# A change to a kernel

A Trainium2 kernel in raw Bass. Each change is traced through the code before it is run; then its result is given, and at the end why.

## The inputs

The reference program's inputs, by name, type and shape:

~~~text
L0_attn_hidden_states: float32 [16, 512, 128]
L0_attn_c_attn_w: float32 [128, 384]
L0_attn_c_attn_b: float32 [384]
L0_attn_c_proj_w: float32 [128, 128]
L0_attn_c_proj_b: float32 [128]
L0_ffn_k0: bool [256, 512]
L0_ffn_k1: bool [512, 512]
L0_ffn_k2: bool [512, 128]
L0_ffn_s0: float32 []
L0_ffn_s1: float32 []
L0_ffn_s2: float32 []
~~~

## The kernel

This version passes the check below. Parts that the changes do not touch are left out, as marked.

~~~python
from contextlib import ExitStack
import concourse.bass as bass
from concourse import mybir
F32 = mybir.dt.float32
F32R = mybir.dt.float32r
BF16 = mybir.dt.bfloat16
ALU = mybir.AluOpType
ACT = mybir.ActivationFunctionType
AX = mybir.AxisListType
HEADS = 16
FOCUS = 1.6
EPS = 1e-5
NEG = -3.0e38
PLACES = (
    ("ffn1_0", -2, (0, 4), (0, 4)),
    ("ffn1_1", -2, (0, 4), (0, 4)),
    ("ffn1_2", -2, (0, 6), (0, 6)),
    ("v", 1, (0, 7), (0, 8)),
    ("ffn1_3", -2, (0, 9), (0, 9)),
    ("xT", 2, (0, 9), (0, 9)),
    ("tok_0", -1, (1, 1), (1, 1)),
    ("tok_1", -1, (1, 2), (1, 2)),
    ("tok_2", -1, (1, 2), (1, 3)),
    ("negmax1", 0, (1, 3), (1, 4)),
    ("tok_3", -1, (1, 5), (1, 5)),
    ("q", 2, (1, 5), (1, 5)),
    ("k", 2, (1, 6), (1, 6)),
    ("ffn2T", -2, (1, 8), (2, 0)),
    ("ffn2", -2, (2, 2), (2, 3)),
    ("attnT", -1, (2, 3), (2, 3)),
    ("proj", -1, (2, 6), (2, 6)),
    ("x1T", -1, (3, 2), (3, 2)),
    ("negmax0", 1, (3, 3), (3, 4)),
# ... lines 34 to 36 left out
    ("ffn0_3", -1, (3, 9), (3, 9)),
)
BANK_USES = tuple((what, batch) for what, batch, _, _ in PLACES)
FFN2_STEPS = ((1, 8), (1, 8), (1, 9), (1, 9))
HIGH_STEPS = {"ffn1_0": (0, 4), "ffn1_1": (0, 5), "ffn1_2": (0, 7), "ffn1_3": (1, 3),
              "x1T": (3, 3), "ffn0_0": (3, 5), "ffn0_1": (3, 6), "ffn0_2": (3, 9), "ffn0_3": (3, 9)}
MIDDLE_STEP = (2, 2)
NEGMAX_SPLIT = (((3, 0), (3, 0), (3, 1), (3, 2)), ((1, 0), (1, 0), (1, 1), (1, 2)))
NEGMAX_ROWS = ((3, 5), (1, 5))
LN_VAR = ((2, 7), (2, 3))
LN_OUT = (((3, 0), (3, 0), (3, 0), (3, 0)), ((2, 7), (2, 7), (2, 7), (2, 7)))
SUM_STEPS = (1, 3, 5, 7)
SUMS_OUT = 9
UNROLL = 2
class At:
    def __init__(self, c, reg=None):
        self.c, self.reg = c, reg
    def __add__(self, k):
        return At(self.c + k, self.reg)
    def times(self, per, plus=0):
        k = self.c * per + plus
        return k if self.reg is None else self.reg * (UNROLL * per) + k
    @property
    def parity(self):
        return self.c % 2
def block_kernel(nc, x, w_qkv, b_qkv, w_proj, b_proj, k0, k1, k2, s0, s1, s2, out):
    B, S, D = x.shape
    H, R = HEADS, D // HEADS
    P = 128
    T = S // P
    F = k0.shape[1]
    FT = F // P
    SCALE = float(R) ** -0.5
    G = 4
    STEPS = 10
    HALF = H // 2
    MAX_RING = 3
    QK_ROWS, MAX_ROW = 72, 72
    ALL_ROWS = MAX_ROW + 3
    FIRST, LAST = -2, B + 1
    LOOP = (3, B - 3)
    assert (D, H, T, FT, R) == (128, 16, 4, 4, 8) and (LOOP[1] - LOOP[0]) % UNROLL == 0
    def live(b):
        return b.reg is not None or 0 <= b.c < B
    USES = len(BANK_USES)
# ... lines 82 to 85 left out
    def use(n, what):
        before = [d for w, d in BANK_USES[:[w for w, _ in BANK_USES].index(what)]]
        if n.reg is None:
            i = used_before[n.c] + sum(0 <= n.c + d < B for d in before)
            return i % 2, i // 2 + 1
        i = used_before[LOOP[0]] + USES * (n.c - LOOP[0]) + len(before)
        return i % 2, n.reg * (UNROLL * USES // 2) + (i // 2 + 1)
    def use_of(b, what):
        return use(b + -dict(BANK_USES)[what], what)
    with ExitStack() as ctx:
        def sb(name, shape, dt=F32):
            return ctx.enter_context(nc.sbuf_tensor(name, shape, dt))
        def sem(name):
            return ctx.enter_context(nc.semaphore(name))
        score_ps = ctx.enter_context(nc.psum_tensor("score_ps", [P, 2, S], F32))
        max_ps = ctx.enter_context(nc.psum_tensor("max_ps", [P, MAX_RING, S], F32))
        av_ps = ctx.enter_context(nc.psum_tensor("av_ps", [P, S], F32))
        bank_ps = ctx.enter_context(nc.psum_tensor("bank_ps", [P, 2, S], F32))
# ... lines 104 to 107 left out
        minus_half = sb("minus_half", [P, T])
        one = sb("one", [1, P])
        exp_one = sb("exp_one", [1, 1])
        wc = sb("wc", [P, 3 * D])
        wqk = sb("wqk", [P, 2, P])
        wp = sb("wp", [P, D])
        ones_bf = sb("ones_bf", [3, S], BF16)
        bqk = sb("bqk", [P, 2])
        bv = sb("bv", [P, D])
        bp = sb("bp", [P, D])
        scales = sb("scales", [P, 3])
        scales2 = sb("scales2", [P, 3])
        w0 = sb("w0", [P, F], F32R)
        w1 = sb("w1", [P, FT, F], F32R)
        w2 = sb("w2", [P, FT, D], F32R)
        stack = [sb(f"stack{i}", [P, H, 2, S], BF16) for i in range(2)]
        x_in = sb("x_in", [P, T, D])
        x_res = sb("x_res", [P, T, D])
        xT = sb("xT", [P, S])
        qk = sb("qk", [P, 2, S])
        parts = sb("parts", [P, 6, S], BF16)
        vaug = [sb(f"vaug{i}", [P, T, H, R + 1]) for i in range(2)]
        negmax = sb("negmax", [P, 2, T, HALF])
        negmax_rest = sb("negmax_rest", [P, 2, T, HALF])
        negmax_parts = sb("negmax_parts", [P, 2, T, 3, HALF], BF16)
        negmaxT = sb("negmaxT", [3 * HALF, 2, S], BF16)
        e = [sb(f"e{i}", [P, STEPS, S]) for i in range(2)]
        avT = sb("avT", [P, G, S])
        recip = sb("recip", [P, 2, H])
        attn = sb("attn", [P, T, D])
        attnT = sb("attnT", [P, S])
        res1 = sb("res1", [P, T, D])
        x1 = sb("x1", [P, T, D])
        stats = sb("stats", [P, 2, T, 6])
        moments = sb("moments", [P, 2, T, 2])
        var_eps = sb("var_eps", [P, 2, T])
        rstd = sb("rstd", [P, 2, T])
        neg_mean = sb("neg_mean", [P, 2, T])
        shift = sb("shift", [P, 2, T])
# ... lines 147 to 150 left out
        h_lo = [sb(f"h{i}_lo", [P, FT, S], F32R) for i in range(2)]
        res2 = sb("res2", [P, T, D])
        raw0 = e[0][:, 0:2, :].rearrange("p a s -> p (a s)").bitcast(mybir.dt.uint8)[:, 0:2 * F]
        raw1 = e[0][:, 2:4, :].rearrange("p a s -> p (a s)").bitcast(mybir.dt.uint8)[:, 0:FT * F]
        raw2 = e[0][:, 4:5, :].rearrange("p a s -> p (a s)").bitcast(mybir.dt.uint8)[:, 0:FT * D]
        w0_half = e[0][:, 5, :]
        w_loaded = sem("w_loaded")
        ffn_loaded = sem("ffn_loaded")
        consts_step = sem("consts_step")
        consts_ready = sem("consts_ready")
        ones_in = [sem(f"ones{i}_in") for i in range(2)]
        setup_step = sem("setup_step")
        x_loaded = sem("x_loaded")
        xres_loaded = sem("xres_loaded")
        xres_biased = sem("xres_biased")
        bank_full = [sem(f"bank{i}_full") for i in range(2)]
        bank_free = [sem(f"bank{i}_free") for i in range(2)]
        split_step = sem("split_step")
        stacked = [sem(f"stacked{i}") for i in range(2)]
        v_ready = sem("v_ready")
        max_scored = sem("max_scored")
        max_taken = sem("max_taken")
        negmax_step = sem("negmax_step")
        negmax_in = [sem(f"negmax_in{i}") for i in range(2)]
        scored = sem("scored")
# ... lines 176 to 188 left out
        def run(eng, iteration):
            for n in range(FIRST, LOOP[0]):
                iteration(At(n))
            with eng.Fori(0, (LOOP[1] - LOOP[0]) // UNROLL) as i:
                for u in range(UNROLL):
                    iteration(At(LOOP[0] + u, i))
            for n in range(LOOP[1], LAST + 1):
                iteration(At(n))
        def wait_full(eng, u):
            eng.wait_ge(bank_full[u[0]], u[1])
        def wait_free(eng, u):
            eng.wait_ge(bank_free[u[0]], u[1])
        def apart(eng):
            eng.nop(nofuse=True)
        def ahead(n, g):
            return (n, 3) if g == 0 else (n + 1, g + -1)
        def last_batch(b):
            return b.reg is None and b.c == B - 1
        def full_slot(b, k):
            return (b.c * 9 + k) % 2
        @block.sync
        def _(sp):
# ... lines 211 to 226 left out
                         k2.rearrange("(a p) n -> p a n", p=P)).then_inc(ffn_loaded, 16)
            for i, s in enumerate((s0, s1, s2)):
                sp.dma_start(scales[:, i:i + 1], s.partition_broadcast(P)).then_inc(ffn_loaded, 16)
            sp.wait_ge(consts_ready, 1)
            for i in range(2):
                sp.dma_start(stack[i][MAX_ROW:ALL_ROWS, :, 1, :],
                             ones_bf[:].unsqueeze(1).broadcast_to([3, H, S])).then_inc(ones_in[i], 16)
            def stack_half(b, half, levels=(0, 1, 2)):
                for a in range(3):
                    for c in range(3):
                        row = R * (3 * a + c)
                        if max(a, c) in levels:
                            src = parts[64 * half:64 * half + 64, c:3 + a + 1:3 + a - c, :]
                            sp.dma_start(stack[b.parity][row:row + R, HALF * half:HALF * half + HALF, :, :],
                                         src).then_inc(stacked[half], 16)
            def store(b):
                sp.wait_ge(ln_step[1], b.times(4, 4))
                sp.dma_start(out_tok[b.times(1)], res2[:]).then_inc(stored, 16)
            def later_half(n):
                b = n + 1
                if not live(b) or (b.reg is None and b.c == 0):
                    return
                sp.wait_ge(split_step, b.times(3, 3))
                apart(sp)
                if live(n + -1):
                    sp.wait_ge(scored, (n + -1).times(G * STEPS, 4 * STEPS))
                stack_half(b, 1)
            def earlier_half(n):
# ... lines 255 to 257 left out
                if b.reg is None and b.c == 0:
                    wait_free(sp, use_of(b, "q"))
                    wait_free(sp, use_of(b, "k"))
                    stack_half(b, 0, levels=(0,))
                    sp.wait_ge(split_step, 2)
                    stack_half(b, 0, levels=(1,))
                    sp.wait_ge(split_step, 3)
                    stack_half(b, 0, levels=(2,))
                    stack_half(b, 1)
                    return
                sp.wait_ge(split_step, b.times(3, 3))
                apart(sp)
                if live(n):
# ... lines 271 to 288 left out
        def _(pool):
            step = 0
            for t, v in ((ident, 0.0), (ident_bf, 0.0), (future_bf, 0.0), (mult, FOCUS)):
                nc.gpsimd.memset(t[:], v).then_inc(consts_step, 1)
                step += 1
            nc.gpsimd.memset(minus_half[:], -0.5).then_inc(consts_step, 1)
            nc.gpsimd.memset(one[:], 1.0).then_inc(consts_step, 1)
            nc.gpsimd.memset(ones_bf[:], 1.0).then_inc(consts_step, 1)
            step += 3
            pool.wait_ge(consts_step, step)
            for t in (ident, ident_bf):
                nc.gpsimd.affine_select(out=t[:], in_=t[:], compare_op=ALU.not_equal, fill=1.0, base=0,
                                        pattern=[[-1, P]], channel_multiplier=1).then_inc(consts_step, 1)
            nc.gpsimd.affine_select(out=future_bf[:], in_=future_bf[:], compare_op=ALU.is_ge, fill=NEG, base=0,
                                    pattern=[[1, P]], channel_multiplier=-1).then_inc(consts_step, 1)
            first_end = max(1, S // 3)
            second_end = max(first_end + 1, 2 * S // 3)
            step += 3
            for h, base, sign in ((0, first_end - 1, -1), (1, -first_end, 1), (2, -second_end, 1),
                                  (1, second_end - 1, -1)):
                pool.wait_ge(consts_step, step)
                nc.gpsimd.affine_select(out=mult[:, :, h:h + 1], in_=mult[:, :, h:h + 1], compare_op=ALU.is_ge,
                                        fill=1.0, base=base, pattern=[[sign * P, T], [0, 1]],
                                        channel_multiplier=sign).then_inc(consts_step, 1)
                step += 1
            pool.wait_ge(consts_step, step)
            nc.gpsimd.memset(recip[:], 1.0).then_inc(consts_ready, 1)
            pool.wait_ge(consts_ready, 1)
            def split(b, k):
                if k == 0:
                    wait_free(pool, use_of(b, "q"))
                    wait_free(pool, use_of(b, "k"))
                else:
                    pool.wait_ge(split_step, b.times(3, k))
                if k == 0:
                    ins = nc.gpsimd.tensor_tensor(qk[:], qk[:], parts[:, 0:4:3, :], ALU.subtract)
                else:
                    ins = nc.gpsimd.tensor_tensor(parts[:, 2:6:3, :], qk[:], parts[:, 1:5:3, :], ALU.subtract)
                ins.then_inc(split_step, 1)
            def mask(n, g, k):
                buf = e[g % 2]
                if k == 0:
                    after, blocks = 4, (buf[:, 0:4, 0:P],)
                elif k == 1:
                    after, blocks = 8, (buf[:, 4:8, 0:P], buf[:, 4:8, 3 * P:S])
                else:
                    halves = buf[:, 8:10, :].rearrange("p h (a c) -> p (h a) c", c=2 * P)
                    after, blocks = 10, (halves[:, :, 0:P],)
                pool.wait_ge(exped, n.times(G * STEPS, STEPS * g + after))
                apart(pool)
                for ap in blocks:
                    last = nc.gpsimd.affine_select(out=ap, in_=ap, compare_op=ALU.is_ge, fill=0.0, base=0,
                                                   pattern=[[0, 4], [1, P]], channel_multiplier=-1)
                last.then_inc(masked, 1)
            def low_part(b, layer, m):
                k = 1 + FT * layer + m
                pool.wait_ge(hi_ready, b.times(9, k + 1))
                nc.gpsimd.tensor_tensor(h_lo[layer][:, m, :], full[:, full_slot(b, k), :],
                                        h_hi[layer][:, m, :].bitcast(F32), ALU.subtract).then_inc(split_ready, 1)
            def rstd_of(b, i):
                pool.wait_ge(ln_step[i], b.times(4, 3))
                nc.gpsimd.tensor_tensor(rstd[:, i, :], var_eps[:, i, :], minus_half[:],
                                        ALU.pow).then_inc(rstd_ready[i], 1)
                pool.wait_ge(rstd_ready[i], b.times(2, 1))
                nc.gpsimd.tensor_tensor(shift[:, i, :], neg_mean[:, i, :], rstd[:, i, :],
                                        ALU.mult).then_inc(rstd_ready[i], 1)
            def iteration(n):
                def low(layer, m):
                    b = n + (-2 if layer else -1)
                    if live(b) and not last_batch(b):
                        low_part(b, layer, m)
                def bias_residual():
                    b = n + -1
                    if live(b):
                        pool.wait_ge(xres_loaded, b.times(16, 16))
                        nc.gpsimd.tensor_tensor(x_res[:], x_res[:], bp[:].unsqueeze(1).broadcast_to([P, T, D]),
                                                ALU.add).then_inc(xres_biased, 1)
                def split_qk(k):
                    b = n + 2
                    if live(b) and not (b.reg is None and b.c == 0):
                        split(b, k)
                def rstd_of_layer(i):
                    b = n + (-2 if i else -1)
                    if live(b):
                        rstd_of(b, i)
                def masks(g, k):
                    if live(n):
                        mask(n, g, k)
                masks(0, 0)
                low(1, 0)
                low(1, 1)
                masks(0, 1)
                low(1, 2)
                masks(0, 2)
                low(1, 3)
                masks(1, 0)
                bias_residual()
                masks(1, 1)
                split_qk(0)
                masks(1, 2)
                rstd_of_layer(1)
                split_qk(2)
                masks(2, 0)
                rstd_of_layer(0)
                masks(2, 1)
                masks(2, 2)
                masks(3, 0)
                low(0, 0)
# ... lines 397 to 404 left out
        def _(act):
            act.wait_ge(consts_ready, 1)
            nc.scalar.activation(exp_one[:], one[0:1, 0:1], ACT.Exp)
            act.wait_ge(w_loaded, 16 * 8)
            def take(u, out_ap, func, **kw):
                wait_full(act, u)
                nc.scalar.activation(out_ap, bank_ps[:, u[0], :], func, **kw).then_inc(bank_free[u[0]], 1)
            def exp(n, g, t):
                act.wait_ge(scored, n.times(G * STEPS, STEPS * g + t + 1))
                if n.reg is None and n.c == 0 and g == 0 and t == 0:
                    act.wait_ge(setup_step, 8)
                if t == 0 and not (n.reg is None and n.c * G + g < 2):
                    act.wait_ge(summed, n.times(G, g - 1))
                nc.scalar.activation(e[g % 2][:, t, :], score_ps[:, t % 2, :], ACT.Exp,
                                     scale=SCALE).then_inc(exped, 1)
            def sums_out(b, g):
                act.wait_ge(summed, b.times(G, g + 1))
                if g == 0 and (b.reg is not None or b.c > 0):
                    wait_full(act, use_of(b + -1, "tok_3"))
                nc.scalar.activation(avT[:, g, :], av_ps[:], ACT.Copy).then_inc(av_out, 1)
            def activation_out(b, k, what, func, **kw):
                if b.reg is not None or b.c * 9 + k >= 2:
                    act.wait_ge(split_ready, b.times(9, k - 1))
                take(use_of(b, what), full[:, full_slot(b, k), :], func, **kw)
            def layernorm_out(b, i, t, src, dst):
                if t == 0:
                    act.wait_ge(rstd_ready[i], b.times(2, 2))
                ins = nc.scalar.activation(dst[:, t, :], src[:, t, :], ACT.Identity,
                                           scale=rstd[:, i, t:t + 1], bias=shift[:, i, t:t + 1])
                if t == T - 1:
                    ins.then_inc(ln_step[i], 1)
            def negmax_rows(b, half):
                wait_free(act, use_of(b, f"negmax{half}"))
                nc.scalar.dma_start(stack[b.parity][MAX_ROW:ALL_ROWS, HALF * half:HALF * half + HALF, 0, :],
                                    negmaxT[:, half, :]).then_inc(negmax_in[half], 16)
            def iteration(n):
                for g in range(G):
                    for t in range(STEPS):
                        if live(n):
                            exp(n, g, t)
                        if (g, t) == NEGMAX_ROWS[0] and live(n + 1):
                            negmax_rows(n + 1, 0)
                        if (g, t) == NEGMAX_ROWS[1] and live(n):
                            negmax_rows(n, 1)
                        for i in range(T):
                            if (g, t) == LN_OUT[0][i] and live(n + -1):
                                layernorm_out(n + -1, 0, i, res1, x1)
                            if (g, t) == LN_OUT[1][i] and live(n + -2):
                                layernorm_out(n + -2, 1, i, res2, res2)
                        if t == SUMS_OUT:
                            if g == 0 and live(n + -1):
                                sums_out(n + -1, 3)
                            if g > 0 and live(n):
                                sums_out(n, g - 1)
                        for what, d, _, step in PLACES:
# ... lines 460 to 464 left out
                            if what == "xT":
                                if live(n + 1):
                                    wait_full(act, use_of(n + 1, "v"))
                                take(use_of(b, what), xT[:], ACT.Copy)
                            if what in ("q", "k"):
                                i = "qk".index(what)
                                if i == 0 and (b.reg is not None or b.c > 0):
                                    for half in range(2):
                                        act.wait_ge(stacked[half], b.times(9 * 16))
                                u = use_of(b, what)
                                wait_full(act, u)
                                nc.scalar.activation(parts[:, 3 * i, :], bank_ps[:, u[0], :], ACT.Identity,
                                                     bias=bqk[:, i:i + 1])
                                take(u, qk[:, i, :], ACT.Identity, bias=bqk[:, i:i + 1])
                            if what == "ffn2T":
                                take(use_of(b, what), attnT[:], ACT.Identity, scale=scales2[:, 2:3])
                            if what == "attnT":
                                take(use_of(b, what), attnT[:], ACT.Copy)
                            if what == "x1T":
                                activation_out(b, 0, what, ACT.Copy)
                            if what[:4] == "ffn0":
                                activation_out(b, 1 + int(what[5]), what, ACT.Relu, scale=scales[:, 0:1])
                        if (g, t) == MIDDLE_STEP and live(n + 2):
                            act.wait_ge(split_step, (n + 2).times(3, 1))
                            nc.scalar.activation(parts[:, 1:5:3, :], qk[:], ACT.Copy).then_inc(split_step, 1)
            run(act, iteration)
        @block.vector
        def _(dve):
            nc.vector.memset(av_ps[:], 0.0).then_inc(setup_step, 1)
            for i in range(2):
                nc.vector.memset(vaug[i][:, :, :, R:R + 1], 1.0).then_inc(setup_step, 1)
# ... lines 496 to 508 left out
            dve.wait_ge(ffn_loaded, 16 * 6)
            nc.vector.tensor_scalar(scales2[:], scales[:], 2.0, None, ALU.mult).then_inc(setup_step, 1)
            nc.vector.tensor_scalar(w0_half, raw0[:, F:2 * F], -2.0, None, ALU.mult).then_inc(setup_step, 1)
            dve.wait_ge(setup_step, 7)
            nc.vector.scalar_tensor_tensor(w0[:], raw0[:, 0:F], 2.0, w0_half, ALU.mult, ALU.add)
            nc.vector.tensor_scalar(w1[:].rearrange("p a n -> p (a n)"), raw1, 2.0, -1.0, ALU.mult, ALU.add)
            nc.vector.tensor_scalar(w2[:].rearrange("p a n -> p (a n)"), raw2, 2.0, -1.0, ALU.mult,
                                    ALU.add).then_inc(setup_step, 1)
            wait_free(dve, use_of(At(0), "q"))
            wait_free(dve, use_of(At(0), "k"))
            nc.vector.tensor_tensor(qk[:], qk[:], parts[:, 0:4:3, :], ALU.subtract).then_inc(split_step, 1)
            dve.wait_ge(split_step, 2)
            nc.vector.tensor_tensor(parts[:, 2:6:3, :], qk[:], parts[:, 1:5:3, :],
                                    ALU.subtract).then_inc(split_step, 1)
            def take_max(b, g, t):
                buf = max_ps[:, (STEPS * g + t) % MAX_RING, :]
                half, h = g // 2, G * (g % 2)
                dve.wait_ge(max_scored, b.times(G * STEPS, STEPS * g + t + 1))
                if t < 4:
                    ins = nc.vector.reduce_max(negmax[:, half, 3, h + t:h + t + 1], buf, AX.X, negate=True)
                elif t < 8:
                    i = h + t - 4
                    nc.vector.reduce_max(negmax[:, half, 2, i:i + 1], buf[:, 0:3 * P], AX.X, negate=True)
                    ins = nc.vector.reduce_max(negmax[:, half, 0, i:i + 1], buf[:, 3 * P:S], AX.X, negate=True)
                else:
                    i = h + 2 * (t - 8)
                    ins = nc.vector.reduce_max(negmax[:, half, 1, i:i + 2],
                                               buf.rearrange("p (h k) -> p h k", h=2), AX.X, negate=True)
                ins.then_inc(max_taken, 1)
            def split_negmax(b, half, k):
                m, r = negmax[:, half], negmax_rest[:, half]
# ... lines 540 to 550 left out
                else:
                    ins = nc.vector.tensor_tensor(lo, r, mid, ALU.subtract)
                ins.then_inc(negmax_step, 1)
            def take_negmaxT(b, half):
                u = use_of(b, f"negmax{half}")
                wait_full(dve, u)
                if b.reg is not None or b.c > 0:
                    dve.wait_ge(negmax_in[half], b.times(16))
                src = bank_ps[0:3 * HALF, u[0], :].bitcast(BF16)[:, 0:S]
                nc.vector.tensor_copy(negmaxT[:, half, :], src).then_inc(bank_free[u[0]], 1)
            def take_v(b):
                u = use_of(b, "v")
                wait_full(dve, u)
                va = vaug[b.parity]
                if b.reg is not None or b.c > 1:
                    dve.wait_ge(summed, b.times(G, -G))
                nc.vector.tensor_tensor(va[:, :, :, 0:R], bank_ps[:, u[0], :].rearrange("p (t h r) -> p t h r", t=T, r=R),
                                        bv[:].rearrange("p (h r) -> p h r", r=R).unsqueeze(1).broadcast_to([P, T, H, R]),
                                        ALU.add).then_inc(bank_free[u[0]], 1)
                wait_free(dve, u)
                nc.vector.tensor_tensor(va[:, :, 0:3, 0:R], va[:, :, 0:3, 0:R],
                                        mult[:].unsqueeze(3).broadcast_to([P, T, 3, R]), ALU.mult).then_inc(v_ready, 1)
            def normalise(b, t):
                u = use_of(b, f"tok_{t}")
                wait_full(dve, u)
                src = bank_ps[:, u[0], :].rearrange("p (h c) -> p h c", c=32)
                nc.vector.reciprocal(recip[:, t % 2, :].unsqueeze(2), src[:, :, R:R + 1]).then_inc(recip_ready, 1)
                dve.wait_ge(recip_ready, b.times(T, t + 1))
                nc.vector.tensor_tensor(attn[:, t, :].rearrange("p (h r) -> p h r", r=R), src[:, :, 0:R],
                                        recip[:, t % 2, :].unsqueeze(2).broadcast_to([P, H, R]),
                                        ALU.mult).then_inc(bank_free[u[0]], 1)
            def layernorm_stats(i, src, u):
                wait_free(dve, u)
                for t in range(T):
                    ins = nc.vector.bn_stats(stats[:, i, t, :], src[:, t, :])
                ins.then_inc(ln_step[i], 1)
            def layernorm_var(b, i):
                dve.wait_ge(ln_step[i], b.times(4, 1))
                apart(dve)
                for t in range(T):
                    ins = nc.vector.bn_aggr(moments[:, i, t, :], stats[:, i, t, :])
                ins.then_inc(ln_step[i], 1)
                dve.wait_ge(ln_step[i], b.times(4, 2))
                nc.vector.tensor_scalar(neg_mean[:, i, :].unsqueeze(2), moments[:, i, :, 0:1], -1.0, None, ALU.mult)
                nc.vector.tensor_scalar(var_eps[:, i, :].unsqueeze(2), moments[:, i, :, 1:2], EPS, None,
                                        ALU.add).then_inc(ln_step[i], 1)
            def high_part(b, k, hi, what):
                wait_free(dve, use_of(b, what))
                nc.vector.tensor_copy(hi, full[:, full_slot(b, k), :]).then_inc(hi_ready, 1)
            def low_part(b, k, hi, lo):
                dve.wait_ge(hi_ready, b.times(9, k + 1))
                nc.vector.tensor_tensor(lo, full[:, full_slot(b, k), :], hi.bitcast(F32),
                                        ALU.subtract).then_inc(split_ready, 1)
            def iteration(n):
                for g in range(G):
                    for t in range(STEPS):
# ... lines 607 to 609 left out
                        for what, d, _, step in PLACES:
# ... lines 611 to 619 left out
                            if what == "ffn2":
                                u = use_of(b, what)
                                wait_full(dve, u)
                                if b.reg is not None or b.c > 0:
                                    dve.wait_ge(stored, b.times(16))
                                nc.vector.tensor_tensor(
                                    res2[:].rearrange("p t d -> p (t d)"), bank_ps[:, u[0], :],
                                    x1[:].rearrange("p t d -> p (t d)"), ALU.add).then_inc(bank_free[u[0]], 1)
                                layernorm_stats(1, res2, u)
                            if what == "proj":
                                u = use_of(b, what)
                                wait_full(dve, u)
                                dve.wait_ge(xres_biased, b.times(1, 1))
                                nc.vector.tensor_tensor(res1[:].rearrange("p t d -> p (t d)"), bank_ps[:, u[0], :],
                                                        x_res[:].rearrange("p t d -> p (t d)"),
                                                        ALU.add).then_inc(bank_free[u[0]], 1)
                                layernorm_stats(0, res1, u)
                        for what, step in HIGH_STEPS.items():
# ... lines 638 to 660 left out
        def _(pe):
            pe.wait_ge(consts_ready, 1)
            pe.wait_ge(w_loaded, 16 * 8)
            pe.wait_ge(setup_step, 5)
            def claim(u):
                if not (isinstance(u[1], int) and u[1] == 1):
                    pe.wait_ge(bank_free[u[0]], u[1] + -1)
                return bank_ps[:, u[0], :]
            def transposes(u, sources, into=None):
                bank = claim(u)
                for i, src in enumerate(sources):
                    last = nc.tensor.transpose(bank[:, P * i:P * i + P], src, ident[:])
                last.then_inc(bank_full[u[0]], 1)
            def max_scores(b, g, t):
                i = STEPS * g + t
                st, out_ap = stack[b.parity], max_ps[:, i % MAX_RING, :]
                if t == 0 and g % 2 == 0:
                    pe.wait_ge(stacked[g // 2], b.times(9 * 16, 9 * 16))
                last_use = i - MAX_RING
                if i < MAX_RING:
                    last_use = max(j - G * STEPS for j in range(G * STEPS) if j % MAX_RING == i)
                if not (b.reg is None and b.c == 0 and last_use < 0):
                    pe.wait_ge(max_taken, b.times(G * STEPS, last_use + 1))
                def part(h, qt, col):
                    width = P * (qt + 1)
                    nc.tensor.matmul(out_ap[:, col:col + width], st[0:QK_ROWS, h, 0, P * qt:P * qt + P],
                                     st[0:QK_ROWS, h, 1, 0:width], start=True, stop=False)
                    return nc.tensor.matmul(out_ap[:, col + width - P:col + width], future_bf[:], ident_bf[:],
                                            start=False, stop=True)
# ... lines 690 to 694 left out
                else:
                    part(G * g + 2 * (t - 8), 1, 0)
                    last = part(G * g + 2 * (t - 8) + 1, 1, 2 * P)
                last.then_inc(max_scored, 1)
            def scores(n, g, t):
                st, out_ap = stack[n.parity], score_ps[:, t % 2, :]
                if t == 0 and g == 0 and n.reg is None and n.c < 2:
                    pe.wait_ge(ones_in[n.c], 16)
                if t == 0 and g % 2 == 0:
                    pe.wait_ge(negmax_in[g // 2], n.times(16, 16))
                if not (n.reg is None and n.c == 0 and g == 0 and t < 2):
                    pe.wait_ge(exped, n.times(G * STEPS, STEPS * g + t - 1))
                def part(h, kt, col):
                    width = S - P * kt
                    return nc.tensor.matmul(out_ap[:, col:col + width], st[0:ALL_ROWS, h, 1, P * kt:P * kt + P],
                                            st[0:ALL_ROWS, h, 0, P * kt:S], start=True, stop=True)
                if t < 4:
                    last = part(G * g + t, 0, 0)
                elif t < 8:
                    part(G * g + t - 4, 1, 0)
                    last = part(G * g + t - 4, 3, 3 * P)
                else:
                    part(G * g + 2 * (t - 8), 2, 0)
                    last = part(G * g + 2 * (t - 8) + 1, 2, 2 * P)
                last.then_inc(scored, 1)
            def sums(b, g, kt, order):
                if order == 0:
                    pe.wait_ge(masked, b.times(3 * G, 3 * g + 1))
                    if g == 0:
                        pe.wait_ge(v_ready, b.times(1, 1))
                    if not (b.reg is None and b.c == 0 and g == 0):
                        pe.wait_ge(av_out, b.times(G, g))
                elif order == 1:
                    pe.wait_ge(masked, b.times(3 * G, 3 * g + 2))
                elif order == 3:
                    pe.wait_ge(masked, b.times(3 * G, 3 * g + 3))
                for j in range(G):
                    if kt == 0:
# ... lines 733 to 744 left out
            def negmax_transposes(b, half):
                u = use_of(b, f"negmax{half}")
                pe.wait_ge(negmax_step, b.times(8, 4 * half + 4))
                bank = claim(u).bitcast(BF16)
                for qt in range(T):
                    last = nc.tensor.transpose(bank[0:3 * HALF, P * qt:P * qt + P],
                                               negmax_parts[:, half, qt].rearrange("p c h -> p (c h)"), ident_bf[:])
                last.then_inc(bank_full[u[0]], 1)
            def token_transposes(b, t):
                if t == 0:
                    pe.wait_ge(av_out, b.times(G, G))
                transposes(use_of(b, f"tok_{t}"), [avT[:, g, P * t:P * t + P] for g in range(G)])
            def ffn(b, what, pairs, splits=()):
                u = use_of(b, what)
                bank = claim(u)
                for i, (w, hi, lo) in enumerate(pairs):
                    if splits:
                        pe.wait_ge(split_ready, b.times(9, splits[i]))
                    nc.tensor.matmul(bank, w, hi, start=(i == 0), stop=False)
                    last = nc.tensor.matmul(bank, w, lo, start=False, stop=(i == len(pairs) - 1))
                last.then_inc(bank_full[u[0]], 1)
            def fill(n, g, t):
                b = n + -2
                for k in range(FT):
                    if (g, t) != FFN2_STEPS[k] or not live(b):
                        continue
                    u = use_of(b, "ffn2T")
                    pe.wait_ge(split_ready, b.times(9, 6 + k))
                    if k == 0:
                        claim(u)
# ... lines 775 to 782 left out
            def fill_bank(b, what):
# ... lines 784 to 790 left out
                if what == "v":
                    bank = claim(u)
                    wait_free(pe, use_of(b, "xT"))
                    for kt in range(T):
                        last = nc.tensor.matmul(bank[:, P * kt:P * kt + P], xT[:, P * kt:P * kt + P],
                                                wc[:, 2 * D:3 * D], start=True, stop=True)
                    last.then_inc(bank_full[u[0]], 1)
                if what == "xT":
                    pe.wait_ge(x_loaded, b.times(16, 16))
                    transposes(u, [x_in[:, i, :] for i in range(T)])
                if what[:3] == "tok":
                    token_transposes(b, int(what[4]))
                if what in ("q", "k"):
                    bank = claim(u)
                    wait_free(pe, use_of(b, "xT"))
                    nc.tensor.matmul(bank, wqk[:, "qk".index(what), :], xT[:],
                                     start=True, stop=True).then_inc(bank_full[u[0]], 1)
                if what == "ffn2":
                    wait_free(pe, use_of(b, "ffn2T"))
                    transposes(u, [attnT[:, P * i:P * i + P] for i in range(T)])
                if what == "attnT":
                    wait_free(pe, use_of(b, "tok_3"))
                    transposes(u, [attn[:, i, :] for i in range(T)])
                if what == "proj":
                    bank = claim(u)
                    wait_free(pe, use_of(b, "attnT"))
                    for i in range(T):
                        last = nc.tensor.matmul(bank[:, P * i:P * i + P], attnT[:, P * i:P * i + P], wp[:],
                                                start=True, stop=True)
                    last.then_inc(bank_full[u[0]], 1)
                if what == "x1T":
                    pe.wait_ge(ln_step[0], b.times(4, 4))
                    transposes(u, [x1[:, i, :] for i in range(T)])
                if what[:4] == "ffn0":
                    m = int(what[5])
                    if m == 0 and b.reg is None and b.c == 0:
                        pe.wait_ge(setup_step, 8)
                    ffn(b, what, [(w0[:, P * m:P * m + P], x1_hi[:], x1_lo[:])], splits=(1,) if m == 0 else ())
            def iteration(n):
# ... lines 830 to 845 left out
_INS = ["L0_attn_hidden_states", "L0_attn_c_attn_w", "L0_attn_c_attn_b", "L0_attn_c_proj_w", "L0_attn_c_proj_b",
        "L0_ffn_k0", "L0_ffn_k1", "L0_ffn_k2", "L0_ffn_s0", "L0_ffn_s1", "L0_ffn_s2"]
def kernel(**inputs):
# ... lines 849 to 854 left out
    for name in _INS:
        a = _np.ascontiguousarray(inputs[name])
        arrays[f"in_{name}"] = a
        args.append(nc.dram_tensor(f"in_{name}", a.shape, _mybir.dt.from_np(a.dtype), kind="ExternalInput").ap())
    shape = arrays[f"in_{_INS[0]}"].shape
    args.append(nc.dram_tensor("out_x", shape, _mybir.dt.float32, kind="ExternalOutput").ap())
# ... lines 861 to 864 left out
~~~

## The check

Each version is built for the chip and then run in the instruction-level simulator with its race detector on. The run must end, and the outputs must be finite and agree with the reference within bounds. A version can fail by a data race, a semaphore race, a deadlock, NaN or inf, wrong values, a read of memory that it has not written, or a refusal by the build. The simulator fills memory that was never written with NaN and refuses most reads of bytes that still belong to an earlier tile.

## Change 1, to the kernel above

~~~diff
--- before.py
+++ after.py
@@ -18,13 +18,13 @@
     ("v", 1, (0, 7), (0, 8)),
     ("ffn1_3", -2, (0, 9), (0, 9)),
     ("xT", 2, (0, 9), (0, 9)),
-    ("tok_0", -1, (1, 1), (1, 1)),
-    ("tok_1", -1, (1, 2), (1, 2)),
-    ("tok_2", -1, (1, 2), (1, 3)),
-    ("negmax1", 0, (1, 3), (1, 4)),
-    ("tok_3", -1, (1, 5), (1, 5)),
-    ("q", 2, (1, 5), (1, 5)),
-    ("k", 2, (1, 6), (1, 6)),
+    ("q", 2, (1, 0), (1, 1)),
+    ("k", 2, (1, 1), (1, 2)),
+    ("tok_0", -1, (1, 2), (1, 2)),
+    ("tok_1", -1, (1, 3), (1, 3)),
+    ("negmax1", 0, (1, 4), (1, 4)),
+    ("tok_2", -1, (1, 5), (1, 5)),
+    ("tok_3", -1, (1, 6), (1, 6)),
     ("ffn2T", -2, (1, 8), (2, 0)),
     ("ffn2", -2, (2, 2), (2, 3)),
     ("attnT", -1, (2, 3), (2, 3)),
@@ -40,7 +40,7 @@
 FFN2_STEPS = ((1, 8), (1, 8), (1, 9), (1, 9))
 HIGH_STEPS = {"ffn1_0": (0, 4), "ffn1_1": (0, 5), "ffn1_2": (0, 7), "ffn1_3": (1, 3),
               "x1T": (3, 3), "ffn0_0": (3, 5), "ffn0_1": (3, 6), "ffn0_2": (3, 9), "ffn0_3": (3, 9)}
-MIDDLE_STEP = (2, 2)
+MIDDLE_STEP = (1, 5)
 NEGMAX_SPLIT = (((3, 0), (3, 0), (3, 1), (3, 2)), ((1, 0), (1, 0), (1, 1), (1, 2)))
 NEGMAX_ROWS = ((3, 5), (1, 5))
 LN_VAR = ((2, 7), (2, 3))
@@ -111,7 +111,6 @@
         wc = sb("wc", [P, 3 * D])
         wqk = sb("wqk", [P, 2, P])
         wp = sb("wp", [P, D])
-        ones_bf = sb("ones_bf", [3, S], BF16)
         bqk = sb("bqk", [P, 2])
         bv = sb("bv", [P, D])
         bp = sb("bp", [P, D])
@@ -125,7 +124,7 @@
         x_res = sb("x_res", [P, T, D])
         xT = sb("xT", [P, S])
         qk = sb("qk", [P, 2, S])
-        parts = sb("parts", [P, 6, S], BF16)
+        parts = [sb(f"parts{i}", [P, 6, S], BF16) for i in range(2)]
         vaug = [sb(f"vaug{i}", [P, T, H, R + 1]) for i in range(2)]
         negmax = sb("negmax", [P, 2, T, HALF])
         negmax_rest = sb("negmax_rest", [P, 2, T, HALF])
@@ -137,7 +136,6 @@
         attn = sb("attn", [P, T, D])
         attnT = sb("attnT", [P, S])
         res1 = sb("res1", [P, T, D])
-        x1 = sb("x1", [P, T, D])
         stats = sb("stats", [P, 2, T, 6])
         moments = sb("moments", [P, 2, T, 2])
         var_eps = sb("var_eps", [P, 2, T])
@@ -154,6 +152,7 @@
         raw1 = e[0][:, 2:4, :].rearrange("p a s -> p (a s)").bitcast(mybir.dt.uint8)[:, 0:FT * F]
         raw2 = e[0][:, 4:5, :].rearrange("p a s -> p (a s)").bitcast(mybir.dt.uint8)[:, 0:FT * D]
         w0_half = e[0][:, 5, :]
+        ones_bf = e[1][:, 0, :].bitcast(BF16)[0:3, 0:S]
         w_loaded = sem("w_loaded")
         ffn_loaded = sem("ffn_loaded")
         consts_step = sem("consts_step")
@@ -230,13 +229,13 @@
             sp.wait_ge(consts_ready, 1)
             for i in range(2):
                 sp.dma_start(stack[i][MAX_ROW:ALL_ROWS, :, 1, :],
-                             ones_bf[:].unsqueeze(1).broadcast_to([3, H, S])).then_inc(ones_in[i], 16)
+                             ones_bf.unsqueeze(1).broadcast_to([3, H, S])).then_inc(ones_in[i], 16)
             def stack_half(b, half, levels=(0, 1, 2)):
                 for a in range(3):
                     for c in range(3):
                         row = R * (3 * a + c)
                         if max(a, c) in levels:
-                            src = parts[64 * half:64 * half + 64, c:3 + a + 1:3 + a - c, :]
+                            src = parts[b.parity][64 * half:64 * half + 64, c:3 + a + 1:3 + a - c, :]
                             sp.dma_start(stack[b.parity][row:row + R, HALF * half:HALF * half + HALF, :, :],
                                          src).then_inc(stacked[half], 16)
             def store(b):
@@ -293,7 +292,7 @@
                 step += 1
             nc.gpsimd.memset(minus_half[:], -0.5).then_inc(consts_step, 1)
             nc.gpsimd.memset(one[:], 1.0).then_inc(consts_step, 1)
-            nc.gpsimd.memset(ones_bf[:], 1.0).then_inc(consts_step, 1)
+            nc.gpsimd.memset(ones_bf, 1.0).then_inc(consts_step, 1)
             step += 3
             pool.wait_ge(consts_step, step)
             for t in (ident, ident_bf):
@@ -320,10 +319,11 @@
                     wait_free(pool, use_of(b, "k"))
                 else:
                     pool.wait_ge(split_step, b.times(3, k))
+                pt = parts[b.parity]
                 if k == 0:
-                    ins = nc.gpsimd.tensor_tensor(qk[:], qk[:], parts[:, 0:4:3, :], ALU.subtract)
+                    ins = nc.gpsimd.tensor_tensor(qk[:], qk[:], pt[:, 0:4:3, :], ALU.subtract)
                 else:
-                    ins = nc.gpsimd.tensor_tensor(parts[:, 2:6:3, :], qk[:], parts[:, 1:5:3, :], ALU.subtract)
+                    ins = nc.gpsimd.tensor_tensor(pt[:, 2:6:3, :], qk[:], pt[:, 1:5:3, :], ALU.subtract)
                 ins.then_inc(split_step, 1)
             def mask(n, g, k):
                 buf = e[g % 2]
@@ -380,14 +380,14 @@
                 masks(0, 1)
                 low(1, 2)
                 masks(0, 2)
+                bias_residual()
+                split_qk(0)
+                masks(1, 0)
                 low(1, 3)
-                masks(1, 0)
-                bias_residual()
+                split_qk(2)
                 masks(1, 1)
-                split_qk(0)
                 masks(1, 2)
                 rstd_of_layer(1)
-                split_qk(2)
                 masks(2, 0)
                 rstd_of_layer(0)
                 masks(2, 1)
@@ -448,7 +448,7 @@
                             negmax_rows(n, 1)
                         for i in range(T):
                             if (g, t) == LN_OUT[0][i] and live(n + -1):
-                                layernorm_out(n + -1, 0, i, res1, x1)
+                                layernorm_out(n + -1, 0, i, res1, res1)
                             if (g, t) == LN_OUT[1][i] and live(n + -2):
                                 layernorm_out(n + -2, 1, i, res2, res2)
                         if t == SUMS_OUT:
@@ -469,11 +469,13 @@
                             if what in ("q", "k"):
                                 i = "qk".index(what)
                                 if i == 0 and (b.reg is not None or b.c > 0):
+                                    act.wait_ge(split_step, b.times(3))
+                                if i == 0 and (b.reg is not None or b.c > 1):
                                     for half in range(2):
-                                        act.wait_ge(stacked[half], b.times(9 * 16))
+                                        act.wait_ge(stacked[half], b.times(9 * 16, -9 * 16))
                                 u = use_of(b, what)
                                 wait_full(act, u)
-                                nc.scalar.activation(parts[:, 3 * i, :], bank_ps[:, u[0], :], ACT.Identity,
+                                nc.scalar.activation(parts[b.parity][:, 3 * i, :], bank_ps[:, u[0], :], ACT.Identity,
                                                      bias=bqk[:, i:i + 1])
                                 take(u, qk[:, i, :], ACT.Identity, bias=bqk[:, i:i + 1])
                             if what == "ffn2T":
@@ -486,7 +488,7 @@
                                 activation_out(b, 1 + int(what[5]), what, ACT.Relu, scale=scales[:, 0:1])
                         if (g, t) == MIDDLE_STEP and live(n + 2):
                             act.wait_ge(split_step, (n + 2).times(3, 1))
-                            nc.scalar.activation(parts[:, 1:5:3, :], qk[:], ACT.Copy).then_inc(split_step, 1)
+                            nc.scalar.activation(parts[n.parity][:, 1:5:3, :], qk[:], ACT.Copy).then_inc(split_step, 1)
             run(act, iteration)
         @block.vector
         def _(dve):
@@ -516,9 +518,9 @@
                                     ALU.add).then_inc(setup_step, 1)
             wait_free(dve, use_of(At(0), "q"))
             wait_free(dve, use_of(At(0), "k"))
-            nc.vector.tensor_tensor(qk[:], qk[:], parts[:, 0:4:3, :], ALU.subtract).then_inc(split_step, 1)
+            nc.vector.tensor_tensor(qk[:], qk[:], parts[0][:, 0:4:3, :], ALU.subtract).then_inc(split_step, 1)
             dve.wait_ge(split_step, 2)
-            nc.vector.tensor_tensor(parts[:, 2:6:3, :], qk[:], parts[:, 1:5:3, :],
+            nc.vector.tensor_tensor(parts[0][:, 2:6:3, :], qk[:], parts[0][:, 1:5:3, :],
                                     ALU.subtract).then_inc(split_step, 1)
             def take_max(b, g, t):
                 buf = max_ps[:, (STEPS * g + t) % MAX_RING, :]
@@ -624,7 +626,7 @@
                                     dve.wait_ge(stored, b.times(16))
                                 nc.vector.tensor_tensor(
                                     res2[:].rearrange("p t d -> p (t d)"), bank_ps[:, u[0], :],
-                                    x1[:].rearrange("p t d -> p (t d)"), ALU.add).then_inc(bank_free[u[0]], 1)
+                                    res1[:].rearrange("p t d -> p (t d)"), ALU.add).then_inc(bank_free[u[0]], 1)
                                 layernorm_stats(1, res2, u)
                             if what == "proj":
                                 u = use_of(b, what)
@@ -698,8 +700,9 @@
                 last.then_inc(max_scored, 1)
             def scores(n, g, t):
                 st, out_ap = stack[n.parity], score_ps[:, t % 2, :]
-                if t == 0 and g == 0 and n.reg is None and n.c < 2:
-                    pe.wait_ge(ones_in[n.c], 16)
+                if t == 0 and g == 0 and n.reg is None and n.c == 0:
+                    pe.wait_ge(ones_in[0], 16)
+                    pe.wait_ge(ones_in[1], 16)
                 if t == 0 and g % 2 == 0:
                     pe.wait_ge(negmax_in[g // 2], n.times(16, 16))
                 if not (n.reg is None and n.c == 0 and g == 0 and t < 2):
@@ -820,7 +823,7 @@
                     last.then_inc(bank_full[u[0]], 1)
                 if what == "x1T":
                     pe.wait_ge(ln_step[0], b.times(4, 4))
-                    transposes(u, [x1[:, i, :] for i in range(T)])
+                    transposes(u, [res1[:, i, :] for i in range(T)])
                 if what[:4] == "ffn0":
                     m = int(what[5])
                     if m == 0 and b.reg is None and b.c == 0:
~~~

### Trace

1. The diff in order.
- PLACES: q and k of batch n+2 move to (1,0)/(1,1), ahead of tok_0. negmax1 now sits between tok_1 and tok_2. This touches bank_ps and bank_full/bank_free.
- MIDDLE_STEP moves to (1,5).
- `ones_bf` becomes a view of e[1]. Both ones_in waits move into batch 0.
- `parts` becomes two buffers indexed by batch parity in SP, Pool, ACT and DVE.
- `x1` goes away; res1 is normalised in place.
- Pool order changes: bias_residual and split_qk(0) come before masks(1,0), and split_qk(2) comes before masks(1,1).
- The ACT wait before q was `stacked >= 144*b` for b>0. It becomes `split_step >= 3*b` for b>0 plus `stacked >= 144*(b-1)` for b>1.

2. Bank ring: does each claim find its predecessor-but-one freed?
- q (1,0) needs ffn1_3 free, taken by ACT at (0,9). k (1,1) needs xT free, ACT (0,9).
- tok_0 (1,2) needs q free, ACT (1,1). tok_1 (1,3) needs k free, ACT (1,2).
- negmax1 (1,4) needs tok_0 free, DVE (1,2). tok_2 (1,5) needs tok_1 free, DVE (1,3). tok_3 (1,6) needs negmax1 free, DVE (1,4).
- The ACT `negmax_rows` at (1,5) needs that same free. Every dependency points to an earlier step. `use` derives its counts from the same tuple, still with the same number of entries.

3. Does xT stay intact? q and k read xT of n+2, written at (0,9) and waited on with `wait_free(pe, use_of(b, "xT"))`. The next overwrite waits for v of n+2 to be full, and its matmuls come after q and k in PE order. TensorE matmuls complete in program order, so xT holds.

4. Could the Pool order deadlock?
- split(b,0) waits for q and k free, ACT (1,2). ACT at (1,5) waits for split_step 3b+1.
- Between the two splits, Pool waits on exped 14 (ACT (1,3)) and hi_ready for ffn1_3 (DVE (1,3)). Neither needs ACT (1,5).
- The third split then waits for 3b+2, which ACT gives at (1,5). bias_residual preceded split_qk(0) before as well. No cycle appears.

5. ones_bf over e[1], partitions 0-2.
- Its shape is 3 x 512 bf16, from 512 fp32 words viewed as 1024 bf16. The Pool memset writes it; SP waits on consts_ready before reading it.
- The raw weights lie in e[0]. The first exp into e[1] is n=0, g=1, behind `scored` 11. PE starts those scores only after ones_in[0] and ones_in[1] both reach 16. The overwrite is ordered.

6. res1 in place.
- The ffn2 add of batch n-2 reads res1 at DVE (2,3). `layernorm_stats(1, res2, u)` then waits for that add's bank_free, before the proj add of n-1 overwrites res1 at (2,6).
- ACT's normalise waits on rstd_ready, which follows the stats. x1T waits for ln_step 4b+4. The DVE read in ffn2 follows the whole x1T and FFN chain. The buffer's lifetime fits.

7. Space. parts adds 6144 B; x1 and ones_bf free 2048 and 1024, so the net is +3072 B.
- Printed tensors: stack 65536, e 40960, w0/w1/w2 12288, wc/wqk/wp 3072, bqk/bv/bp 1032, scales 24, x_in/x_res/xT 6144, qk 4096, parts 12288, vaug 4608, negmax group 2944, avT 8192, recip 128, attn/attnT/res1 6144, statistics 384, minus_half/one/exp_one 532, h_lo 16384, res2 2048. Sum: 186804 B.
- Several tensors (ident, mult, full, h_hi, x1_hi and others) are declared in lines left out, so the total cannot be formed. The Trainium skill's SBUF page gives about 208 KiB usable, 212992 B. No overflow is shown, though the margin may be thin.

8. qk reuse. q of b overwrites qk after `split_step >= 3*b`, meaning the third split of b-1 has finished reading. For b=1 that is 3, from the DVE setup. Closed by the new wait.

9. parts reuse. Batch b reuses the buffer of b-2, and stacked >= 144*(b-1) should mean batches 0..b-2 are all in. That holds only if no DMA of b-1 adds to the same semaphore early. Are batches kept apart on stacked[half]?
- In steady state, later_half for b=n+1 waits for all `scored` of n-1. PE reached those past max_scores(n,2,0), which waited for batch n's stacked[1]. So half 1 of n is complete before n+1 is issued.
- For half 0, the `if live(n):` body in earlier_half is left out. PE passes max_scores(n+1,0,0) at (1,0), so a scored wait over groups 0-1 would order it.

10. First trips, where the scored waits are absent. Batch 0: earlier_half(-2) issues nine DMAs on stacked[0], then nine on stacked[1]. Batch 1, half 0: earlier_half(-1), live(-1) false, so only split_step 6 orders it. That needs k of batch 1, filled at PE (1,1) of iteration -1, after max_scores(0,0,0) at (1,0) waited for stacked[0] >= 144. Half 0 is ordered, by PE order.

11. Batch 1, half 1: later_half(0) has b=1. It waits for split_step >= 6, and `if live(n + -1)` is false.
- split_step 6 comes from Pool after ACT (1,5) of iteration -1. ACT's q take of batch 1 used to wait for stacked[1] >= 144. Now `b.c > 1` skips it, and split_step >= 3 says nothing about DMA completion.
- PE's wait for batch 0's stacked[1] >= 144 is only at max_scores(0,2,0), (3,0) of iteration -1, later than all that split_step 6 needs.
- So batch 0's nine half-1 DMAs and batch 1's nine can be in flight together on stacked[1].
- The Trainium skill's DMA page says completion is not FIFO per issuing engine, and that two DMAs in flight sharing a semaphore can fill each other's count. PE's 144 can then be met by batch 1's increments while rows of stack[0] are still unwritten.

12. Does another printed wait restore the order? max_scores(0,1,*) adds none on stacked, and negmax_rows(0,0) falls after PE (3,0). ACT's q for b=2 waits for 144 only in iteration 0, and that count can be mixed too. SP's `iteration` is left out; a load wait ahead of later_half(0) could hide the gap, but no printed line does.

13. Weighing. Banks, res1, ones_bf, qk and the Pool order close. The fault is the start-up case of stacked[1]: the count of batch 0 can be met by increments of batch 1. The mixed semaphore comes first; the early read of stack[0] is its consequence. The forecast is a semaphore race, with doubt left by SP's unseen iteration order.

Verdict before the run: it fails with a semaphore race (chance of passing: 37 in 100).

### Result

The version failed with a semaphore race.

~~~text
SemaphoreRace: SP (I-109) increments semaphore 116:stacked1 from 144 to 160 and is not ordered after PE (I-4602)'s wait for it >= 144, which can be met by SP (I-85) (incremented it to 16), SP (I-86) (incremented it to 32), SP (I-87) (incremented it to 48), SP (I-88) (incremented it to 64), SP (I-89) (incremented it to 80), SP (I-90) (incremented it to 96), SP (I-91) (incremented it to 112), SP (I-92) (incremented it to 128), SP (I-93) (incremented it to 144) and also by SP (I-86) (incremented it to 32), SP (I-87) (incremented it to 48), SP (I-88) (incremented it to 64), SP (I-89) (incremented it to 80), SP (I-90) (incremented it to 96), SP (I-91) (incremented it to 112), SP (I-92) (incremented it to 128), SP (I-93) (incremented it to 144) and this update: on hardware the wait may pass after either.
~~~

## Trying a fix

Step 11 found it: SP I-85 to I-93 are batch 0's nine increments of stacked1, SP I-109 is batch 1's first, and PE I-4602 waits for 144. The repair can order I-109 after all nine increments; the branch of later_half without a scored wait is exactly that start-up case.

~~~diff
--- before.py
+++ after.py
@@ -250,4 +250,6 @@
                 if live(n + -1):
                     sp.wait_ge(scored, (n + -1).times(G * STEPS, 4 * STEPS))
+                else:
+                    sp.wait_ge(stacked[1], 9 * 16)
                 stack_half(b, 1)
             def earlier_half(n):
~~~

The else branch is reached only for n = 0. SP then waits for the full 144 of batch 0 before batch 1 adds to stacked1, which also cleans ACT's wait for batch 2. Those nine DMAs are already issued, so no cycle arises, and no count or space changes. Half 0 rests on PE's order around (1, 0) and (1, 1), in lines left out, so a second race could have been hidden there. Chance of passing: 85 in 100.

The patched version passed the check.

The pass bears out the cause: with SP's wait for 144 on `stacked[1]`, no race is left, and none shows on `stacked[0]`. This cures the fault and keeps every part of the change. It gives up the overlap of batch 0's and batch 1's half-1 DMAs. The doubt about half 0, raised before this run, rested on left-out lines. The patched version was not run on a chip.

## Why change 1 failed

The deciding rule is on the Trainium skill's DMA page: DMAs in flight that share a semaphore can fill each other's count. Before the change, ACT waited for 144 on both halves ahead of batch 1's q, which `split_step` 6 needs, so batch 1's DMAs followed batch 0's completion. A chip could be harmed: PE may read rows of `stack[0]` before they land (not run).

The trace in hindsight. The forecast was right, and step 11 decided it. The space sum in step 7 recounts to 186804 B. Steps 9, 10 and 11 place `max_scores` at (1,0) and (3,0) although PE's `iteration` is left out; `NEGMAX_SPLIT` fits that but does not print it. Step 9 also left the `if live(n):` body of `earlier_half` open. The failing result settles step 12's doubt: nothing unseen on SP supplied the order. It left step 10 open. The patched version adds no wait on `stacked[0]` and passes, which agrees with step 10's conclusion that half 0 is ordered.

To carry over. When a buffer is doubled and the wait that guarded its reuse is relaxed by one batch, check whether that wait also kept two batches of DMAs off one shared completion semaphore. Do so above all in the first batches, where other waits are skipped.
